# Sharing block 0's row products between the Scalar and Vector engines in the node-update stage, and reordering the Vector engine's last step

A Trainium2 kernel in raw Bass, reviewed for correctness before it was run.

## The reference

~~~python
import numpy as np
import jax
import jax.numpy as jnp
def _softmax(x, axis=-1):
    return jax.nn.softmax(x, axis=axis)
def _gelu(x):
    return jax.nn.gelu(x, approximate=True)
def _silu(x):
    return jax.nn.silu(x)
def _sigmoid(x):
    return jax.nn.sigmoid(x)
def _layernorm(x, axis=-1, eps=1e-05):
    m = jnp.mean(x, axis=axis, keepdims=True)
    v = jnp.var(x, axis=axis, keepdims=True)
    return (x - m) / jnp.sqrt(v + eps)
def _scatter_add(tgt, idx, src, axis=0):
    return tgt.at[idx].add(src)
def _segment_sum(src, seg, n):
    return jax.ops.segment_sum(src, seg, n)
kernel_name = 'mk_gnn_preln_d1_gnn_r32_729cb2'
def setup_inputs(seed: int=0):
    np.random.seed(seed)
    _w = jnp.asarray
    def _rec_inputs():
        import jax
        import jax.numpy as jnp
        _gk = jax.random.key(seed)
        x = -1.686e-05 + 1 * jax.random.normal(jax.random.fold_in(_gk, 1), (3125, 160), jnp.float32)
        src = jax.random.randint(jax.random.fold_in(_gk, 2), (50000,), 0, 3125, jnp.int32)
        dst = jnp.minimum((3125 * jax.random.uniform(jax.random.fold_in(_gk, 3), (50000,)) ** 2.0).astype(jnp.int32), 99999)
        _o = jnp.argsort(dst, stable=True)
        src = src[_o]
        dst = dst[_o]
        edge_attr_4 = 0.0007022 + 0.999661 * jax.random.normal(jax.random.fold_in(_gk, 11), (50000, 4), jnp.float32)
        node_vec1 = -0.00915711 + 0.999674 * jax.random.normal(jax.random.fold_in(_gk, 13), (3125, 1), jnp.float32)
        return (x, src, dst, edge_attr_4, node_vec1)
    x, src, dst, edge_attr_4, node_vec1 = _rec_inputs()
    def _L0_gnn_setup():
        import jax, jax.numpy as jnp
        import numpy as np
        MUL0, MUL1 = (64, 32)
        INV_SQRT3 = 1.0 / np.sqrt(3.0)
        def _split(x):
            return (x[:, :MUL0], x[:, MUL0:].reshape(x.shape[0], MUL1, 3))
        def _merge(o0, o1):
            return jnp.concatenate([o0, o1.reshape(o1.shape[0], -1)], axis=-1)
        def _tp(x0, x1, y0, y1, w000, w011, w101, w110):
            fan0 = x0.shape[1] * y0.shape[1] + x1.shape[1] * y1.shape[1]
            fan1 = x0.shape[1] * y1.shape[1] + x1.shape[1] * y0.shape[1]
            out0 = (jnp.einsum('eu,ev,uvw->ew', x0, y0, w000) + INV_SQRT3 * jnp.einsum('euk,evk,uvw->ew', x1, y1, w110)) / np.sqrt(fan0)
            out1 = (jnp.einsum('eu,evk,uvw->ewk', x0, y1, w011) + jnp.einsum('euk,ev,uvw->ewk', x1, y0, w101)) / np.sqrt(fan1)
            return (out0, out1)
        def _lin(x0, x1, w0, w1):
            return (x0 @ w0 / np.sqrt(x0.shape[1]), jnp.einsum('euk,uv->evk', x1, w1) / np.sqrt(x1.shape[1]))
        key = jax.random.key(seed)
        ks = jax.random.split(key, 20)
        N, E = (50000, 15625)
        inp = {'node_features': jax.random.normal(ks[0], (N, MUL0 + 3 * MUL1), dtype=jnp.float32), 'edge_index': jax.random.randint(ks[1], (2, E), 0, N, dtype=jnp.int64), 'edge_attr_tensor': jax.random.normal(ks[2], (E, 4), dtype=jnp.float32), 'node_attr_scalar_raw': jax.random.normal(ks[3], (N, 1), dtype=jnp.float32), 'wm000': jax.random.normal(ks[4], (MUL0, 1, MUL0), dtype=jnp.float32), 'wm011': jax.random.normal(ks[5], (MUL0, 1, MUL1), dtype=jnp.float32), 'wm101': jax.random.normal(ks[6], (MUL1, 1, MUL1), dtype=jnp.float32), 'wm110': jax.random.normal(ks[7], (MUL1, 1, MUL0), dtype=jnp.float32), 'lm0': jax.random.normal(ks[8], (MUL0, MUL0), dtype=jnp.float32), 'lm1': jax.random.normal(ks[9], (MUL1, MUL1), dtype=jnp.float32), 'wu000': jax.random.normal(ks[10], (MUL0, MUL0, MUL0), dtype=jnp.float32), 'wu011': jax.random.normal(ks[11], (MUL0, MUL1, MUL1), dtype=jnp.float32), 'wu101': jax.random.normal(ks[12], (MUL1, MUL0, MUL1), dtype=jnp.float32), 'wu110': jax.random.normal(ks[13], (MUL1, MUL1, MUL0), dtype=jnp.float32), 'lu0': jax.random.normal(ks[14], (MUL0, MUL0), dtype=jnp.float32), 'lu1': jax.random.normal(ks[15], (MUL1, MUL1), dtype=jnp.float32)}
        return inp
    _L0_gnn_all = _L0_gnn_setup()
    _L0_gnn_in = {k: v for k, v in _L0_gnn_all.items() if k in ('wm000', 'wm011', 'wm101', 'wm110', 'lm0', 'lm1', 'wu000', 'wu011', 'wu101', 'wu110', 'lu0', 'lu1')}
    del _L0_gnn_all
    return {'x': x, 'src': src, 'dst': dst, 'edge_attr_4': edge_attr_4, 'node_vec1': node_vec1, 'L0_gnn_wm000': _L0_gnn_in['wm000'], 'L0_gnn_wm011': _L0_gnn_in['wm011'], 'L0_gnn_wm101': _L0_gnn_in['wm101'], 'L0_gnn_wm110': _L0_gnn_in['wm110'], 'L0_gnn_lm0': _L0_gnn_in['lm0'], 'L0_gnn_lm1': _L0_gnn_in['lm1'], 'L0_gnn_wu000': _L0_gnn_in['wu000'], 'L0_gnn_wu011': _L0_gnn_in['wu011'], 'L0_gnn_wu101': _L0_gnn_in['wu101'], 'L0_gnn_wu110': _L0_gnn_in['wu110'], 'L0_gnn_lu0': _L0_gnn_in['lu0'], 'L0_gnn_lu1': _L0_gnn_in['lu1']}
def reference(x, src, dst, edge_attr_4, node_vec1, L0_gnn_wm000, L0_gnn_wm011, L0_gnn_wm101, L0_gnn_wm110, L0_gnn_lm0, L0_gnn_lm1, L0_gnn_wu000, L0_gnn_wu011, L0_gnn_wu101, L0_gnn_wu110, L0_gnn_lu0, L0_gnn_lu1):
    import jax
    import jax.numpy as jnp
    def _L0_gnn_ref(node_features, edge_index, edge_attr_tensor, node_attr_scalar_raw, wm000, wm011, wm101, wm110, lm0, lm1, wu000, wu011, wu101, wu110, lu0, lu1):
        import jax, jax.numpy as jnp
        import numpy as np
        MUL0, MUL1 = (64, 32)
        INV_SQRT3 = 1.0 / np.sqrt(3.0)
        def _split(x):
            return (x[:, :MUL0], x[:, MUL0:].reshape(x.shape[0], MUL1, 3))
        def _merge(o0, o1):
            return jnp.concatenate([o0, o1.reshape(o1.shape[0], -1)], axis=-1)
        def _tp(x0, x1, y0, y1, w000, w011, w101, w110):
            fan0 = x0.shape[1] * y0.shape[1] + x1.shape[1] * y1.shape[1]
            fan1 = x0.shape[1] * y1.shape[1] + x1.shape[1] * y0.shape[1]
            out0 = (jnp.einsum('eu,ev,uvw->ew', x0, y0, w000) + INV_SQRT3 * jnp.einsum('euk,evk,uvw->ew', x1, y1, w110)) / np.sqrt(fan0)
            out1 = (jnp.einsum('eu,evk,uvw->ewk', x0, y1, w011) + jnp.einsum('euk,ev,uvw->ewk', x1, y0, w101)) / np.sqrt(fan1)
            return (out0, out1)
        def _lin(x0, x1, w0, w1):
            return (x0 @ w0 / np.sqrt(x0.shape[1]), jnp.einsum('euk,uv->evk', x1, w1) / np.sqrt(x1.shape[1]))
        N = node_features.shape[0]
        row, col = (edge_index[0], edge_index[1])
        r_vec = edge_attr_tensor[:, :3]
        dist = edge_attr_tensor[:, 3:4]
        e0 = dist
        e1 = r_vec[:, None, :]
        xj0, xj1 = _split(node_features[col])
        m0, m1 = _tp(xj0, xj1, e0, e1, wm000, wm011, wm101, wm110)
        d0, d1 = _lin(xj0, xj1, lm0, lm1)
        msgs = _merge(m0 + d0, m1 + d1)
        agg = jax.ops.segment_sum(msgs, row, num_segments=N)
        a0, a1 = _split(agg)
        x0, x1 = _split(node_features)
        u0, u1 = _tp(x0, x1, a0, a1, wu000, wu011, wu101, wu110)
        ud0, ud1 = _lin(x0, x1, lu0, lu1)
        return node_features + _merge(u0 + ud0, u1 + ud1)
    edge_index = jnp.stack([src, dst])
    h = jnp.maximum(_layernorm(x, axis=-1), 0.0)
    x = x + _L0_gnn_ref(h, edge_index, edge_attr_4, node_vec1, L0_gnn_wm000, L0_gnn_wm011, L0_gnn_wm101, L0_gnn_wm110, L0_gnn_lm0, L0_gnn_lm1, L0_gnn_wu000, L0_gnn_wu011, L0_gnn_wu101, L0_gnn_wu110, L0_gnn_lu0, L0_gnn_lu1)
    return x
_drawn_inputs = setup_inputs
def setup_inputs(seed=0):
    import zlib
    import numpy as np
    out = dict(_drawn_inputs(seed))
    spreads = {}
    factors = {}
    for name, (base, spread) in spreads.items():
        noise = np.random.default_rng([zlib.crc32(name.encode()), seed]).standard_normal(out[name].shape)
        drawn = base * np.exp(spread * noise) if base else spread * noise
        out[name] = jnp.asarray(drawn.astype(out[name].dtype))
    for name, factor in factors.items():
        out[name] = (out[name] * factor).astype(out[name].dtype)
    return out
~~~

## The kernel before

This version passed the check below.

Parts that the change does not touch are left out, as marked.

~~~python
from contextlib import ExitStack
import numpy as np
import concourse.bass as bass
from concourse import mybir
def gnn_layer(nc, x, src, dst, edge_attr, wm000, wm011, wm101, wm110, lm0, lm1,
              wu000, wu011, wu101, wu110, lu0, lu1, out):
    f32, i32 = mybir.dt.float32, mybir.dt.int32
    ALU, ACT, AX = mybir.AluOpType, mybir.ActivationFunctionType, mybir.AxisListType
    N, D = x.shape
    E = src.shape[0]
    M0, M1 = lm0.shape[0], lm1.shape[0]
    V = 3 * M1
    P = 128
    NB = 25
    B = N // NB
    assert B * NB == N and B <= P and M0 + V == D
    EC = -(-E // P)
    TAIL = E - (P - 1) * EC
    assert 0 < TAIL <= EC
    SC = 17
    NSC = EC // SC
    assert NSC * SC == EC
    REC = 6
    GT = 2
    GE = GT * P
    NG = (E - NB) // GE + NB
    NSLOT = 8
    NPART = 4
    AHEAD = 3
    NT = NG * GT
    DUMP = P * NT
    NPAD = P * EC - E
    GH, GD, GR, GV = 0, D, 2 * D, 2 * D + 3 * M0
    GW = GV + M1
    HALF = GW // 2
    NCH = -(-GW // P)
    GREST = GW - (NCH - 1) * P
    MAGIC = 12582912.0
    FAN_M = M0 + M1
# ... lines 40 to 44 left out
    NC = C0 + C1
    TQ = 4
    HC = 16
    VA = M0 - 2 * HC
    NTC = NC - HC
    NQ = NTC // TQ
    assert 2 * M0 == P and NQ * TQ == NTC and VA % (2 * TQ) == 0
    h_dram = nc.dram_tensor("h_dram", (N, D), f32, kind="Internal").ap()
    t011_dram = nc.dram_tensor("t011_dram", (NB, B, M1 * M1), f32, kind="Internal").ap()
    h0t_dram = nc.dram_tensor("h0t_dram", (NB, M0, B), f32, kind="Internal").ap()
    rec_dram = nc.dram_tensor("rec_dram", (P * NT + NPAD, REC), f32, kind="Internal").ap()
    ctx = ExitStack()
    with ctx:
        def sb(name, shape, dt=f32):
            return ctx.enter_context(nc.sbuf_tensor(name, shape, dt))
        def sem(name):
            return ctx.enter_context(nc.semaphore(name))
        hx_sb = sb("hx_sb", [B, NB, D])
        G = sb("G", [P, NB, 2, HALF])
# ... lines 64 to 77 left out
        EARLY = SC
        NEXT = 4 * SC
        HB = (NB + 1) // 2
        assert (NB + 1) * (NEXT - EARLY) <= HB * EC
        ZB = -(-NT * REC // GW)
        early = ExitStack()
        def eb(name, shape, dt=f32):
            return early.enter_context(nc.sbuf_tensor(name, shape, dt))
# ... lines 86 to 110 left out
        big = early.enter_context(nc.sbuf_tensor("one_hot_blocks", [P, NB + 1, EC], f32))
        scan = early.enter_context(nc.sbuf_tensor("running_places", [P, HB, EC], f32))
        tst = scan[0:B, :, :].rearrange("p b t -> p (b t)")[:, 0:M1 * M1]
        cps_bank = early.enter_context(nc.psum_tensor("count_prefix", [P, 512], f32))
        cps = cps_bank[:, 0:2 * (NB + 1)].rearrange("p (i b) -> p i b", i=2)
        psH = early.enter_context(nc.psum_tensor("psH", [P, 512], f32))
        psL = early.enter_context(nc.psum_tensor("psL", [P, 512], f32))
        psT0 = early.enter_context(nc.psum_tensor("psT0", [P, 2, 512], f32))
        with early, nc.Block() as block:
# ... lines 120 to 220 left out
            def _(act):
                act.wait_ge(s["blocks_ready"], 1)
                act.activation(local[:, :], blk[:, :], ACT.Copy, scale=-float(B), bias=1.0).then_inc(s["local_begun"], 1)
                act.wait_ge(s["attrs_loaded"], 32)
                act.wait_ge(s["edges_loaded"], 64)
                act.wait_ge(s["rows_ready"], 1)
                def step(c0, slot, value):
                    act.wait_ge(s[f"scattered{slot}"], value) if value is not None else None
                    cols = bass.ds(c0, SC)
                    act.activation(stage_row[:, slot, :], row_f[:, cols], ACT.Copy).then_inc(s[f"staged{slot}"], 1)
# ... lines 231 to 244 left out
                def scaled(ap, c):
                    n_scaled[0] += 1
                    act.activation(ap, ap, ACT.Copy, scale=float(c)).then_inc(ws, 1)
                def scaled_rows(r0, n, c0, w, c):
                    done = 0
# ... lines 250 to 297 left out
            def _(dve):
# ... lines 299 to 304 left out
                link(dve.tensor_copy(src_f[:, :], src_i[:, :]))
                link(dve.tensor_scalar(t1[:, :], src_f[:, :], 1.0 / B, 0.5 / B - 0.5, ALU.mult, ALU.add))
                link(dve.tensor_scalar(t2[:, :], t1[:, :], MAGIC, None, ALU.add))
                link(dve.tensor_scalar(blk[:, :], t2[:, :], -MAGIC, None, ALU.add))
# ... lines 309 to 319 left out
                ceil0, ceil1, ngr, incl, first, base = (small[:, i, :] for i in range(6))
                link(dve.tensor_scalar(ceil0, cps[:, 1, :], 1.0 / GE, 0.5 - 0.5 / GE, ALU.mult, ALU.add))
                link(dve.tensor_scalar(ceil1, ceil0, MAGIC, None, ALU.add))
                link(dve.tensor_scalar(ngr, ceil1, -MAGIC, None, ALU.add))
# ... lines 324 to 326 left out
                link(dve.memset(first[:, NB:NB + 1], float(NG)))
                link(dve.scalar_tensor_tensor(base, first, float(GE), cps[:, 0, :], ALU.mult, ALU.add))
                def rank_columns(c0, c1, held):
                    w, cs = c1 - c0, slice(c0, c1)
                    places = scan[:, :, :].rearrange("p b t -> p (b t)")[:, 0:held * w].rearrange(
                        "p (b t) -> p b t", b=held)
                    for b0 in range(0, NB + 1, held):
# ... lines 334 to 340 left out
                        if c1 < EC:
                            link(dve.tensor_copy(carry[:, b0:b0 + held], places[:, :, w - 1]))
                        link(dve.tensor_tensor(big[:, b0:b0 + held, cs], big[:, b0:b0 + held, cs], places, ALU.mult))
                    link(dve.tensor_reduce(t2[:, cs], big[:, :, cs].rearrange("p b t -> p t b"), AX.X, ALU.add))
                    link(dve.tensor_scalar(src_f[:, cs], t2[:, cs], -1.0, None, ALU.add))
                    link(dve.tensor_scalar(t1[:, cs], src_f[:, cs], 1.0 / P, 0.5 / P - 0.5, ALU.mult, ALU.add))
                    link(dve.tensor_scalar(t2[:, cs], t1[:, cs], MAGIC, None, ALU.add))
                    link(dve.tensor_scalar(t1[:, cs], t2[:, cs], -MAGIC, None, ALU.add))
                    link(dve.scalar_tensor_tensor(t2[:, cs], t1[:, cs], -float(P), src_f[:, cs],
                                                  ALU.mult, ALU.add))
                    link(dve.scalar_tensor_tensor(row_f[:, cs], t2[:, cs], float(NT), t1[:, cs], ALU.mult, ALU.add))
                    link(dve.tensor_scalar(t1[:, cs], blk[:, cs], float(NB), None, ALU.is_equal))
                    link(dve.tensor_scalar(t2[:, cs], src_f[:, cs], float(DUMP - NG * GE), None, ALU.add))
                    link(dve.tensor_tensor(t2[:, cs], t2[:, cs], row_f[:, cs], ALU.subtract))
                    link(dve.tensor_tensor(t2[:, cs], t2[:, cs], t1[:, cs], ALU.mult))
                    link(dve.tensor_tensor(row_f[:, cs], row_f[:, cs], t2[:, cs], ALU.add))
                    dve.sem_inc(s["rows_ready"], 1)
# ... lines 358 to 364 left out
                def each(a):
                    return a.unsqueeze(2).broadcast_to([B, NB, D])
                link(dve.tensor_reduce(mv[:, 0, :], xv, AX.X, ALU.add))
                link(dve.tensor_scalar(mv[:, 0, :], mv[:, 0, :], 1.0 / D, None, ALU.mult))
                link(dve.tensor_tensor(xc, xv, each(mv[:, 0, :]), ALU.subtract))
                link(dve.tensor_tensor(sq, xc, xc, ALU.mult))
                link(dve.tensor_reduce(mv[:, 1, :], sq, AX.X, ALU.add))
                link(dve.tensor_scalar(mv[:, 1, :], mv[:, 1, :], 1.0 / D, 1e-5, ALU.mult, ALU.add))
                dve.sem_inc(s["var_ready"], 1)
                dve.wait_ge(s["std_ready"], 1)
                link(dve.reciprocal(mv[:, 2, :], mv[:, 3, :]))
                link(dve.tensor_tensor(sq, xc, each(mv[:, 2, :]), ALU.mult))
                link(dve.tensor_scalar(xc, sq, 0.0, None, ALU.max))
                dve.tensor_copy(h_sb[:, :, 0:M0], xc[:, :, 0:M0]).then_inc(s["h_ready"], 1)
# ... lines 379 to 381 left out
                gview = big[:, :, :].rearrange("p b t -> p (b t)")[:, 0:NB * NG].rearrange("p (b g) -> p g b", b=NB)
                link(dve.tensor_tensor(gview, gidx[:, :].unsqueeze(2).broadcast_to([P, NG, NB]),
                                       incl[:, None, 0:NB].broadcast_to([P, NG, NB]), ALU.is_ge))
                link(dve.tensor_reduce(gidx[:, :], gview, AX.X, ALU.add))
                link(dve.tensor_scalar(gblk_i[:, :], gidx[:, :], float(NB - 1), None, ALU.min))
# ... lines 387 to 406 left out
        rec = sums.enter_context(nc.sbuf_tensor("rec", [P, NSLOT, GT, REC], f32))
        Z = sums.enter_context(nc.sbuf_tensor("Z", [P, NSLOT, GT, GW], f32))
        O = sums.enter_context(nc.sbuf_tensor("O", [P, NSLOT, GT, B], f32))
        rv = sums.enter_context(nc.sbuf_tensor("rv", [P, 2, GT, 3, M1], f32))
        nodes = sums.enter_context(nc.sbuf_tensor("node_numbers", [P, B], f32))
        gp = sums.enter_context(nc.psum_tensor("G_part", [P, NPART, 2, 512], f32))
# ... lines 413 to 417 left out
        LOOPS, LEFT = divmod(NG, NSLOT)
        assert LEFT >= AHEAD and NSLOT % NPART == 0
        rec_rows = rec_dram[0:P * NT, :].rearrange("(p t) c -> p t c", p=P)
        def groups(eng, body):
# ... lines 422 to 426 left out
        with sums, nc.Block() as block:
# ... lines 428 to 448 left out
            def _(act):
                def scale_rows(g, turn, slot):
                    act.wait_ge(gathered[slot], turn * (16 * GT) + 16 * GT)
                    for j in range(GT):
                        act.activation(Z[:, slot, j, GD:GD + D], Z[:, slot, j, GH:GH + D], ACT.Copy,
                                       scale=rec[:, slot, j, 5:6]).then_inc(q["edge_products"], 1)
                        for k in range(1, 3):
                            lo = GR + k * M0
                            act.activation(Z[:, slot, j, lo:lo + M0], Z[:, slot, j, GH:GH + M0], ACT.Copy,
                                           scale=rec[:, slot, j, 2 + k:3 + k]).then_inc(q["edge_products"], 1)
                groups(act, scale_rows)
            @block.tensor
# ... lines 461 to 473 left out
            def _(dve):
# ... lines 475 to 481 left out
                def products(g, turn, slot):
# ... lines 483 to 486 left out
                    dve.wait_ge(q["G_part_ready"], g + 1)
                    dve.tensor_tensor(O[:, slot, :, :], nodes[:, None, :].broadcast_to([P, GT, B]),
                                      c[:, :, 0:1].broadcast_to([P, GT, B]), ALU.is_equal).then_inc(q["products"], 1)
                    dve.wait_ge(gathered[slot], turn * (16 * GT) + 16 * GT)
                    dve.tensor_tensor(rv[:, h, :, :, :], zs[:, :, M0:D].rearrange("p j (k u) -> p j k u", k=3),
                                      c[:, :, 2:5].unsqueeze(3).broadcast_to([P, GT, 3, M1]), ALU.mult
                                      ).then_inc(q["rv_step"], 1)
                    dve.tensor_tensor(zs[:, :, GR:GR + M0], zs[:, :, 0:M0], c[:, :, 2:3].broadcast_to([P, GT, M0]),
                                      ALU.mult).then_inc(q["products"], 1)
                    dve.wait_ge(q["rv_step"], g + 1)
                    dve.tensor_reduce(zs[:, :, GV:GW], rv[:, h, :, :, :].rearrange("p j k u -> p j u k"), AX.X, ALU.add
                                      ).then_inc(q["products"], 1)
                def block_numbers(g0, n):
                    return nc.values_load_multi_w_load_instructions(
                        gblk_i[0:1, bass.ds(g0, n)], engines=[mybir.EngineType.DVE], min_val=0, max_val=NB - 1)[1]
                for g in range(AHEAD):
# ... lines 503 to 509 left out
                at = block_numbers(LOOPS * NSLOT, LEFT)
                for slot in range(LEFT):
                    if slot + AHEAD < LEFT:
                        products(LOOPS * NSLOT + slot + AHEAD, LOOPS, slot + AHEAD)
                    add(LOOPS * NSLOT + slot, slot, at[slot])
        up = ExitStack()
        def ub(name, shape):
            return up.enter_context(nc.sbuf_tensor(name, shape, f32))
        Gs = ub("Gs", [B, 2, GW])
        hs = ub("hs", [B, 2, D])
        GT_ = ub("GT", [P, 2, NCH, B])
        a_sb = ub("agg", [B, 2, D])
        a00 = ub("a00", [B, 2, 2, M0])
        a0T = ub("a0T", [P, 2, B])
        hb = ub("hb", [P, HC, B])
        pairsT = ub("pairsT", [P, 2, HC, B])
        t011 = ub("t011", [B, 2, M1, M1])
        pairs = ub("pairs", [B, 2, NTC * P])
        q3 = ub("q3", [B, 3, M1 * M1])
        PT = ub("PT", [P, 2, TQ, B])
        sumT = ub("sumT", [P, 2, B])
        fold = ub("fold", [P, M0])
        prod = ub("prod", [B, 3, 2, M1, M1])
        vsum = ub("vsum", [B, 2, 3, M1])
        res = ub("res", [B, 2, D])
        psA = up.enter_context(nc.psum_tensor("psA", [P, 2, 512], f32))
        psO = up.enter_context(nc.psum_tensor("psO", [P, 2, 512], f32))
        psT = up.enter_context(nc.psum_tensor("psT", [P, 2, 512], f32))
        psP = up.enter_context(nc.psum_tensor("psP", [P, 2, 512], f32))
        u = {n: sem(n) for n in (
            "block_staged", "preparing", "prepared", "T101_ready", "T101_used", "products_by_vector",
            "products_by_pool", "vsum_ready", "pairs_by_vector", "pairs_by_pool", "pairs_by_scalar", "pool_step",
            "chunks_transposed", "chunks_copied", "chunks_summed", "res_ready", "res_stored",
            "hb_in", "loads_begun", "fold_made", "sums_copied", "out0_ready")}
        NPREP = 5
        out_v = out.rearrange("(b p) f -> p b f", p=B)
        PREP_AT = (0, 1, 2)
        T_AT = 3
        VP = 16
        stored = [sem("stored0"), sem("stored1")]
        t011_in = [sem("t011_in0"), sem("t011_in1")]
        hs_in = [sem("hs_in0"), sem("hs_in1")]
        def pipelined(eng, step):
            loops = (NB - 2) // 2
            with eng.Fori(0, loops) as i:
                for slot in range(2):
                    step(i * 2 + slot, slot, i * 2 + slot + 1)
            for b in range(2 * loops, NB):
                step(b, b % 2, b + 1 if b + 1 < NB else None)
        def from_second(eng, step):
            step(0, 0)
            loops = (NB - 2) // 2
            with eng.Fori(0, loops) as i:
                for n in range(2):
                    step(i * 2 + n + 1, 1 - n)
            for b in range(2 * loops + 1, NB):
                step(b, b % 2)
        def pairs_free(b):
            return 1 if isinstance(b, int) and b == 0 else b * NQ - NQ + 2
        def vectors(a, slot):
            return a[:, slot, M0:D].rearrange("p (k u) -> p k u", k=3)
        with up, nc.Block() as block:
            @block.scalar
            def _(act):
                act.sem_inc(u["chunks_copied"], 2)
                act.sem_inc(u["prepared"], 1)
                def stage(b, slot):
                    act.activation(Gs[:, slot, :], G[0:B, bass.ds(b, 1), :, :].rearrange("p b i f -> p (b i f)"),
                                   ACT.Copy).then_inc(u["block_staged"], 1)
                def prepare(b, slot, part):
                    act.wait_ge(u["preparing"], 3 * b + 1 + part)
                    def copy(dst, of):
                        act.activation(dst, of, ACT.Copy).then_inc(u["prepared"], 1)
                    if part == 0:
                        copy(GT_[:, slot, 0:4, :], psA[:, 0, 0:4 * B].rearrange("p (c n) -> p c n", c=4))
                        copy(GT_[0:GREST, slot, 4, :], psA[0:GREST, 1, 0:B])
                    elif part == 1:
                        copy(a_sb[:, slot, :], psA[0:B, 0, 0:D])
                        copy(a00[:, slot, :, :], psA[0:B, 0, None, 0:M0].broadcast_to([B, 2, M0]))
                    else:
                        copy(a0T[:, slot, :], psA[:, 1, 0:B])
                def pair(b, slot, r):
                    row = 2 * HC + r
                    act.activation(pairs[:, slot, r * M0:(r + 1) * M0], a_sb[:, slot, 0:M0], ACT.Copy,
                                   scale=hs[:, slot, row:row + 1]).then_inc(u["pairs_by_scalar"], 1)
                def all_pairs(b, slot, rows):
                    act.wait_ge(u["prepared"], NPREP * b + 4)
                    act.wait_ge(hs_in[slot], (b - slot) * 8 + 16)
                    for r in rows:
                        pair(b, slot, r)
                def step(b, slot, nxt):
                    for c in range(NQ):
                        act.wait_ge(u["chunks_transposed"], b * NQ + c + 1)
                        act.wait_ge(u["chunks_summed"], b * NQ + c + 1)
                        act.activation(PT[:, c % 2, :, :], psP[:, c % 2, 0:TQ * B].rearrange("p (c n) -> p c n", c=TQ),
                                       ACT.Copy).then_inc(u["chunks_copied"], 1)
                        if nxt is not None:
                            if c in PREP_AT:
                                prepare(nxt, 1 - slot, PREP_AT.index(c))
                            if c > 0:
                                all_pairs(nxt, 1 - slot, range(VA * (c - 1) // (NQ - 1), VA * c // (NQ - 1)))
                    if not isinstance(b, int) or b + 2 < NB:
                        stage(b + 2, slot)
                    act.wait_ge(u["chunks_summed"], b * NQ + NQ + 2)
                    act.activation(sumT[:, slot, :], psO[:, slot, 0:B], ACT.Copy).then_inc(u["sums_copied"], 1)
                for i in range(2):
                    half = slice(i * M0, (i + 1) * M0)
                    act.activation(fold[half, :], ident[half, half], ACT.Copy).then_inc(u["fold_made"], 1)
                stage(0, 0)
                for part in range(3):
                    prepare(0, 0, part)
                all_pairs(0, 0, range(VA))
                stage(1, 1)
                pipelined(act, step)
            @block.tensor
            def _(pe):
                pe.sem_inc(u["chunks_summed"], 2)
                idn = ident[0:B, 0:B]
                def prepare(b, slot, part):
                    if part == 0:
                        pe.wait_ge(u["block_staged"], b + 1)
                        pe.wait_ge(u["prepared"], NPREP * b + 1)
                        for c in range(4):
                            pe.transpose(psA[:, 0, c * B:(c + 1) * B], Gs[:, slot, c * P:(c + 1) * P], idn)
                        last = pe.transpose(psA[0:GREST, 1, 0:B], Gs[:, slot, 4 * P:GW], idn)
                    elif part == 1:
                        pe.wait_ge(u["prepared"], NPREP * b + 3)
                        for c in range(NCH):
                            k = P if c < NCH - 1 else GREST
                            last = pe.matmul(psA[0:B, 0, 0:D], GT_[0:k, slot, c, :], Wm[0:k, c, :],
                                             start=c == 0, stop=c == NCH - 1)
                    else:
                        pe.wait_ge(u["prepared"], NPREP * b + 5)
                        last = pe.transpose(psA[:, 1, 0:B], a00[:, slot, :, :].rearrange("p i v -> p (i v)"), idn)
                    last.then_inc(u["preparing"], 1)
                def first_products(b, slot):
                    pe.wait_ge(u["T101_used"], b + 1)
                    pe.wait_ge(u["prepared"], NPREP * b + 6)
                    for i in range(2):
                        last = pe.matmul(psT[0:B, i, :], a0T[0:M0, slot, :],
                                         W101[:, i * 16:(i + 1) * 16, :].rearrange("p u w -> p (u w)"),
                                         start=True, stop=True)
                    last.then_inc(u["T101_ready"], 1)
                def fold_sums(b, slot):
                    pe.wait_ge(u["sums_copied"], b + 1)
                    pe.matmul(psO[0:B, slot, P:P + M0], sumT[:, slot, :], fold[:, :], start=True, stop=True
                              ).then_inc(u["out0_ready"], 1)
                def step(b, slot):
                    nxt = b + 1 if not isinstance(b, int) or b + 1 < NB else None
                    pe.wait_ge(u["pairs_by_vector"], b + 1)
                    pe.wait_ge(u["res_ready"], 2 * b + 1)
                    chunks = iter(range(NC))
                    def sum_chunk(pairs_T, ch):
                        turn = next(chunks)
                        half = slice(turn % 2 * M0, (turn % 2 + 1) * M0)
                        return pe.matmul(psO[half, slot, 0:B], W0[:, ch, :], pairs_T,
                                         start=turn < 2, stop=turn >= NC - 2)
                    for c in range(NQ + 1):
                        if c < NQ:
                            pe.wait_ge(u["chunks_copied"], b * NQ + c + 1)
                            if 2 * TQ * c < VA:
                                pe.wait_ge(u["pairs_by_scalar"], VA * b + 2 * TQ * (c + 1))
                            else:
                                pe.wait_ge(u["pairs_by_pool"], b + 2)
                            for m in range(TQ):
                                ch = c * TQ + m
                                last = pe.transpose(psP[:, c % 2, m * B:(m + 1) * B],
                                                    pairs[:, slot, ch * P:(ch + 1) * P], idn)
                            last.then_inc(u["chunks_transposed"], 1)
                        if nxt is not None and c in PREP_AT:
                            prepare(nxt, 1 - slot, PREP_AT.index(c))
                        if nxt is not None and c == T_AT:
                            first_products(nxt, 1 - slot)
                        for ch in range(HC * c // (NQ + 1), HC * (c + 1) // (NQ + 1)):
                            sum_chunk(pairsT[:, slot, ch, :], ch)
                        if c == 1 and (not isinstance(b, int) or b > 0):
                            fold_sums(b - 1, 1 - slot)
                        if c > 0:
                            pe.wait_ge(u["chunks_copied"], b * NQ + c + 2)
                            for m in range(TQ):
                                last = sum_chunk(PT[:, (c - 1) % 2, m, :], HC + (c - 1) * TQ + m)
                            last.then_inc(u["chunks_summed"], 1)
                for part in range(3):
                    prepare(0, 0, part)
                first_products(0, 0)
                pe.wait_ge(u["fold_made"], 2)
                from_second(pe, step)
                fold_sums(NB - 1, (NB - 1) % 2)
            @block.gpsimd
            def _(pool):
                pool.sem_inc(u["pairs_by_pool"], 1)
                def make_pairs(b, slot):
                    pool.wait_ge(u["prepared"], NPREP * b + 4)
                    pool.wait_ge(hs_in[slot], (b - slot) * 8 + 16)
                    pool.wait_ge(u["chunks_summed"], pairs_free(b))
                    pool.wait_ge(u["pairs_by_pool"], b + 1)
                    a, h = a_sb[:, slot, :], hs[:, slot, :]
                    for k in range(3):
                        lo = M0 + k * M1
                        pool.tensor_tensor(q3[:, k, :].rearrange("p (u v) -> p u v", v=M1),
                                           h[:, lo:lo + M1].unsqueeze(2).broadcast_to([B, M1, M1]),
                                           a[:, None, lo:lo + M1].broadcast_to([B, M1, M1]), ALU.mult
                                           ).then_inc(u["pool_step"], 1)
                    pool.wait_ge(u["pool_step"], 4 * b + 3)
                    pool.tensor_tensor(q3[:, 0, :], q3[:, 0, :], q3[:, 1, :], ALU.add).then_inc(u["pool_step"], 1)
                    pool.wait_ge(u["pool_step"], 4 * b + 4)
                    pool.tensor_tensor(pairs[:, slot, VA * M0:NTC * P], q3[:, 0, :], q3[:, 2, :], ALU.add
                                       ).then_inc(u["pairs_by_pool"], 1)
                def products(b, slot):
                    pool.wait_ge(t011_in[slot], (b - slot) * 8 + 16)
                    pool.wait_ge(u["vsum_ready"], b + 1)
                    pool.tensor_tensor(prod[:, :, 0, 0:VP, :], t011[:, slot, None, 0:VP, :].broadcast_to([B, 3, VP, M1]),
                                       vectors(a_sb, slot)[:, :, 0:VP].unsqueeze(3).broadcast_to([B, 3, VP, M1]),
                                       ALU.mult).then_inc(u["products_by_pool"], 1)
                def step(b, slot, nxt):
                    products(b, slot)
                    if nxt is not None:
                        make_pairs(nxt, 1 - slot)
                make_pairs(0, 0)
                pipelined(pool, step)
            @block.vector
            def _(dve):
                dve.sem_inc(u["T101_used"], 1)
                dve.sem_inc(u["res_ready"], 4)
                dve.sem_inc(u["vsum_ready"], 1)
                def make_pairs(b, slot):
                    dve.wait_ge(u["prepared"], NPREP * b + 6)
                    dve.wait_ge(u["hb_in"], b * 32 + 32)
                    dve.wait_ge(u["chunks_summed"], pairs_free(b))
                    dve.tensor_tensor(pairsT[:, slot, :, :], hb[:, :, :], a0T[:, slot, None, :].broadcast_to([P, HC, B]),
                                      ALU.mult).then_inc(u["pairs_by_vector"], 1)
                def second_products(b, slot):
                    dve.wait_ge(u["T101_ready"], b + 1)
                    dve.wait_ge(hs_in[slot], (b - slot) * 8 + 16)
                    dve.wait_ge(u["vsum_ready"], b + 1)
                    dve.tensor_tensor(
                        prod[:, :, 1, :, :],
                        psT[0:B, :, :].rearrange("p i (c w) -> p (i c) w", w=M1)[:, None, :, :].broadcast_to([B, 3, M1, M1]),
                        vectors(hs, slot).unsqueeze(3).broadcast_to([B, 3, M1, M1]), ALU.mult
                    ).then_inc(u["T101_used"], 1)
                    dve.wait_ge(t011_in[slot], (b - slot) * 8 + 16)
                    n = M1 - VP
                    dve.tensor_tensor(prod[:, :, 0, VP:M1, :], t011[:, slot, None, VP:M1, :].broadcast_to([B, 3, n, M1]),
                                      vectors(a_sb, slot)[:, :, VP:M1].unsqueeze(3).broadcast_to([B, 3, n, M1]),
                                      ALU.mult).then_inc(u["products_by_vector"], 1)
                def vector_sums(b, slot):
                    dve.wait_ge(u["T101_used"], b + 2)
                    dve.wait_ge(u["products_by_vector"], b + 1)
                    dve.wait_ge(u["products_by_pool"], b + 1)
                    dve.tensor_reduce(vsum[:, slot, :, :], prod[:, :, :, :, :].rearrange("p k i c w -> p k w (i c)"),
                                      AX.X, ALU.add).then_inc(u["vsum_ready"], 1)
                def finish(b, slot):
                    at = bass.ds(b, 1)
                    dve.wait_ge(u["out0_ready"], b + 1)
                    dve.wait_ge(u["res_stored"], b + 1)
                    dve.wait_ge(u["vsum_ready"], b + 2)
                    dve.tensor_tensor(res[:, slot, None, 0:M0], psO[0:B, slot, None, P:P + M0], hx_sb[:, at, 0:M0], ALU.add
                                      ).then_inc(u["res_ready"], 1)
                    dve.tensor_tensor(res[:, slot, None, M0:D].rearrange("p b (u k) -> p b u k", k=3),
                                      vsum[:, slot, :, :].rearrange("p k u -> p u k")[:, None, :, :],
                                      hx_sb[:, at, M0:D].rearrange("p b (u k) -> p b u k", k=3), ALU.add
                                      ).then_inc(u["res_ready"], 1)
                def step(b, slot):
                    second_products(b, slot)
                    vector_sums(b, slot)
                    if not isinstance(b, int) or b > 0:
                        finish(b - 1, 1 - slot)
                    if not isinstance(b, int) or b + 1 < NB:
                        make_pairs(b + 1, 1 - slot)
                make_pairs(0, 0)
                from_second(dve, step)
                finish(NB - 1, (NB - 1) % 2)
            @block.sync
            def _(sp):
                sp.sem_inc(u["res_stored"], 2)
                def load_hb(b):
                    for i in range(2):
                        rows = h0t_dram[bass.ds(b, 1), i * HC:(i + 1) * HC, :].rearrange("b u n -> b (u n)")
                        sp.dma_start(hb[i * M0:(i + 1) * M0, :, :].rearrange("p u n -> p (u n)")[:, None, :],
                                     rows[None, :, :].broadcast_to([M0, 1, HC * B])).then_inc(u["hb_in"], 16)
                def load(b, slot):
                    sp.dma_start(hs[:, slot, None, :], h_dram.rearrange("(b p) f -> p b f", p=B)[:, bass.ds(b, 1), :]
                                 ).then_inc(hs_in[slot], 16)
                    sp.dma_start(t011[:, slot, :, :].rearrange("p v w -> p (v w)")[:, None, :],
                                 t011_dram[bass.ds(b, 1), :, :].rearrange("b p f -> p b f")
                                 ).then_inc(t011_in[slot], 16)
                def step(b, slot, nxt):
                    if not isinstance(b, int) or b + 2 < NB:
                        sp.wait_ge(u["pairs_by_vector"], b + 2)
                        sp.sem_inc(u["loads_begun"], 1)
                        load_hb(b + 2)
                        sp.wait_ge(u["pairs_by_scalar"], b * VA + VA)
                        sp.sem_inc(u["loads_begun"], 1)
                        sp.wait_ge(u["pairs_by_pool"], b + 2)
                        sp.sem_inc(u["loads_begun"], 1)
                        sp.wait_ge(u["T101_used"], b + 2)
                        sp.sem_inc(u["loads_begun"], 1)
                        sp.wait_ge(u["products_by_pool"], b + 1)
                        sp.wait_ge(u["products_by_vector"], b + 1)
                        sp.sem_inc(u["loads_begun"], 1)
                        load(b + 2, slot)
                    sp.wait_ge(u["res_ready"], 2 * b + 6)
                    sp.dma_start(out_v[:, bass.ds(b, 1), :], res[:, slot, None, :]).then_inc(stored[slot], 16)
                    sp.wait_ge(stored[slot], (b - slot) * 8 + 16)
                    sp.sem_inc(u["res_stored"], 1)
                load(0, 0)
                load_hb(0)
                load(1, 1)
                sp.wait_ge(u["pairs_by_vector"], 1)
                load_hb(1)
                pipelined(sp, step)
                sp.wait_ge(stored[0], 16 * ((NB + 1) // 2))
                sp.wait_ge(stored[1], 16 * (NB // 2))
_INS = ["x", "src", "dst", "edge_attr_4"] + ["L0_gnn_" + n for n in (
    "wm000", "wm011", "wm101", "wm110", "lm0", "lm1", "wu000", "wu011", "wu101", "wu110", "lu0", "lu1")]
def kernel(**inputs):
    import concourse.bacc as _bacc
    from concourse.bass_utils import run_bass_kernel_spmd as _run
    nc = _bacc.Bacc("TRN2", target_bir_lowering=False, num_devices=1)
    arrays, args = {}, []
    for name in _INS:
        a = np.ascontiguousarray(inputs[name])
        arrays[f"in_{name}"] = a
        args.append(nc.dram_tensor(f"in_{name}", a.shape, mybir.dt.from_np(a.dtype), kind="ExternalInput").ap())
    shape = arrays["in_x"].shape
    args.append(nc.dram_tensor("out", shape, mybir.dt.float32, kind="ExternalOutput").ap())
    gnn_layer(nc, *args)
    r = _run(nc, [arrays], core_ids=[0])
    return r.results[0]["out"]
~~~

## The change

The start of the update stage is shortened by splitting the first block's 32 row products. ScalarE makes the first `VA - VF` rows one at a time, and VectorE makes the last `VF` rows in one broadcast multiply after its own `make_pairs(0, 0)`. Both count into one semaphore, renamed `rows_paired`, so the waits in TensorE and the load queue keep their thresholds. At the tail, VectorE finishes the second-last block before it forms the last block's vector sums, which lets that store begin earlier.

~~~diff
--- before.py
+++ after.py
@@ -537,15 +537,16 @@
         psT = up.enter_context(nc.psum_tensor("psT", [P, 2, 512], f32))
         psP = up.enter_context(nc.psum_tensor("psP", [P, 2, 512], f32))
         u = {n: sem(n) for n in (
             "block_staged", "preparing", "prepared", "T101_ready", "T101_used", "products_by_vector",
-            "products_by_pool", "vsum_ready", "pairs_by_vector", "pairs_by_pool", "pairs_by_scalar", "pool_step",
+            "products_by_pool", "vsum_ready", "pairs_by_vector", "pairs_by_pool", "rows_paired", "pool_step",
             "chunks_transposed", "chunks_copied", "chunks_summed", "res_ready", "res_stored",
             "hb_in", "loads_begun", "fold_made", "sums_copied", "out0_ready")}
         NPREP = 5
         out_v = out.rearrange("(b p) f -> p b f", p=B)
         PREP_AT = (0, 1, 2)
         T_AT = 3
+        VF = 16
         VP = 16
         stored = [sem("stored0"), sem("stored1")]
         t011_in = [sem("t011_in0"), sem("t011_in1")]
         hs_in = [sem("hs_in0"), sem("hs_in1")]
@@ -590,9 +591,9 @@
                         copy(a0T[:, slot, :], psA[:, 1, 0:B])
                 def pair(b, slot, r):
                     row = 2 * HC + r
                     act.activation(pairs[:, slot, r * M0:(r + 1) * M0], a_sb[:, slot, 0:M0], ACT.Copy,
-                                   scale=hs[:, slot, row:row + 1]).then_inc(u["pairs_by_scalar"], 1)
+                                   scale=hs[:, slot, row:row + 1]).then_inc(u["rows_paired"], 1)
                 def all_pairs(b, slot, rows):
                     act.wait_ge(u["prepared"], NPREP * b + 4)
                     act.wait_ge(hs_in[slot], (b - slot) * 8 + 16)
                     for r in rows:
@@ -617,9 +618,9 @@
                     act.activation(fold[half, :], ident[half, half], ACT.Copy).then_inc(u["fold_made"], 1)
                 stage(0, 0)
                 for part in range(3):
                     prepare(0, 0, part)
-                all_pairs(0, 0, range(VA))
+                all_pairs(0, 0, range(VA - VF))
                 stage(1, 1)
                 pipelined(act, step)
             @block.tensor
             def _(pe):
@@ -667,9 +668,9 @@
                     for c in range(NQ + 1):
                         if c < NQ:
                             pe.wait_ge(u["chunks_copied"], b * NQ + c + 1)
                             if 2 * TQ * c < VA:
-                                pe.wait_ge(u["pairs_by_scalar"], VA * b + 2 * TQ * (c + 1))
+                                pe.wait_ge(u["rows_paired"], VA * b + 2 * TQ * (c + 1))
                             else:
                                 pe.wait_ge(u["pairs_by_pool"], b + 2)
                             for m in range(TQ):
                                 ch = c * TQ + m
@@ -770,14 +771,21 @@
                                       hx_sb[:, at, M0:D].rearrange("p b (u k) -> p b u k", k=3), ALU.add
                                       ).then_inc(u["res_ready"], 1)
                 def step(b, slot):
                     second_products(b, slot)
+                    if isinstance(b, int) and b == NB - 1:
+                        finish(b - 1, 1 - slot)
+                        vector_sums(b, slot)
+                        return
                     vector_sums(b, slot)
                     if not isinstance(b, int) or b > 0:
                         finish(b - 1, 1 - slot)
-                    if not isinstance(b, int) or b + 1 < NB:
-                        make_pairs(b + 1, 1 - slot)
+                    make_pairs(b + 1, 1 - slot)
                 make_pairs(0, 0)
+                dve.wait_ge(hs_in[0], 16)
+                dve.tensor_tensor(pairs[:, 0, (VA - VF) * M0:VA * M0].rearrange("p (u v) -> p u v", v=M0),
+                                  hs[:, 0, M0 - VF:M0].unsqueeze(2).broadcast_to([B, VF, M0]),
+                                  a_sb[:, 0, None, 0:M0].broadcast_to([B, VF, M0]), ALU.mult).then_inc(u["rows_paired"], VF)
                 from_second(dve, step)
                 finish(NB - 1, (NB - 1) % 2)
             @block.sync
             def _(sp):
@@ -797,9 +805,9 @@
                     if not isinstance(b, int) or b + 2 < NB:
                         sp.wait_ge(u["pairs_by_vector"], b + 2)
                         sp.sem_inc(u["loads_begun"], 1)
                         load_hb(b + 2)
-                        sp.wait_ge(u["pairs_by_scalar"], b * VA + VA)
+                        sp.wait_ge(u["rows_paired"], b * VA + VA)
                         sp.sem_inc(u["loads_begun"], 1)
                         sp.wait_ge(u["pairs_by_pool"], b + 2)
                         sp.sem_inc(u["loads_begun"], 1)
                         sp.wait_ge(u["T101_used"], b + 2)
~~~

## The check

The check is the build for the chip, then a run in the instruction-level simulator with its race detector on. The run must end, and the outputs must be finite and agree with the reference within bounds. The ways it can end:

A. it passes
B. a data race: two accesses to the same memory (SBUF, PSUM or DRAM) that nothing orders, a PSUM bank conflict among them
C. a semaphore race: a wait that different increments can meet, or an increment or clear that is not ordered with a wait and can change what the wait sees
D. deadlock or hang: instructions wait on each other for ever, whether the build finds the cycle, the simulator stops, or the run times out
E. NaN or inf turns up in an output or on the way
F. wrong values: finite, but they differ from the reference by more than the check allows
G. a read of memory that was never written or still holds another tile's data, or an access out of bounds
H. the build refuses the kernel: no space, an operand or instruction that the hardware rules do not allow, or a check of the builder such as low-precision accumulation
I. the chip stops the program with an error

## The review, before the run

The sizes are M0 = 64, HC = 16, VA = 32 and VF = 16. With M1 = 32 the chunk counts should come to NC = 40, NTC = 24 and NQ = 6; C0 and C1 are not shown.

**Values and layout of the new multiply.** ScalarE's row r uses `row = 2 * HC + r`, so rows 16..31 use columns 48..63 of `hs`. VectorE uses `hs[:, 0, M0 - VF:M0]`, the same columns, and writes `pairs[:, 0, 1024:2048]`, the same places. Shapes are [125, 16, 64] throughout, and both inputs start at partition 0. Safe.

**Inputs of the new multiply.** `a_sb` is covered by `make_pairs(0, 0)`, which waits for `prepared` >= 6; `a_sb` is complete at 4. `hs` is covered by `dve.wait_ge(hs_in[0], 16)`. Nothing used `pairs` slot 0 earlier in this block. Safe.

**Total counts.** Block 0 gives 16 increments of 1 and one of 16, which is 32. Later blocks give 32 from ScalarE alone. The thresholds `VA * b + ...` still match at block boundaries.

**`rows_paired` within block 0.** This place deserves the least trust. TensorE waits with `pe.wait_ge(u["rows_paired"], VA * b + 2 * TQ * (c + 1))`, which is 8, 16, 24 and 32. The old single producer counted rows in order, so 8 meant rows 0..7. Now VectorE's single `.then_inc(u["rows_paired"], VF)` lifts the count from 0 to 16 for rows 16..31. The wait for 8 can therefore be met with none of rows 0..7 written, and the wait for 16 with none of rows 8..15.

Something else would have to order TensorE after ScalarE's rows, or VectorE after them:
- VectorE needs `prepared` >= 6, `hb_in` and `hs_in[0]`. The last `prepared` increment comes from `copy(a0T...)`, which precedes `all_pairs(0, 0, ...)`, so the two producers run side by side.
- TensorE at c = 0 has `pairs_by_vector` >= 1, `res_ready` and `fold_made`, all available without the rows.
- `chunks_copied` starts at 2, so the waits for 1 and 2 at c = 0 and c = 1 pass at once. Only c = 2 needs a ScalarE copy that follows the rows.

So the first two quads have no other guard. The engine costs are close: sixteen ScalarE rows of 64 take roughly 3.8 µs, against about 2000 plus 1024 elements on VectorE, roughly 3.4 µs. VectorE's 16 can plausibly land while ScalarE is near row 14. Even when the timing is kind, the wait can be met by either engine's unordered increments, and `pairs` is then read without an order to its writer.

**Waits for 24 and 32.** Before TensorE passes c = 2, ScalarE can add at most 16 + 6 = 22, so 24 needs VectorE's part. By then `chunks_copied` >= 3 proves ScalarE's rows. Safe.

**The load queue.** Its wait for 32 follows `pairs_by_vector` >= 2, which comes after VectorE's multiply in program order. The remaining 16 must then be ScalarE's. Reloading `hs` slot 0 is safe.

**Last step reordered.** At b = 24, `finish(23)` needs `vsum_ready` >= 25; the count is 1 + 24. It needs `out0_ready` >= 24, which TensorE gives at c = 1 of step 24. That step needs `res_ready` >= 49 and has 4 + 46 = 50. The final `finish(24)` needs `vsum_ready` 26 and has it. `make_pairs(b + 1)` is unconditional now, but step 24 returns first. No deadlock.

**Build.** An increment of 16 on a compute instruction is unusual in this kernel. The Trainium skill's overview page lists compute semaphores as incrementing by 1, so a refusal is possible but not likely.

The fix is a separate semaphore for VectorE's part, waited for at c = 2 and 3, with ScalarE's count adjusted.

Chances: A 6%, B 15%, C 70%, D 1%, E 2%, F 1%, G 1%, H 4%, I 0%.

Forecast: C

## The result

The version failed with a semaphore race.

~~~text
SemaphoreRace: PE (I-2119) waits for semaphore $167 rows_paired >= 8, which can be met by Activation (I-1681) (incremented it to 1), Activation (I-1682) (incremented it to 2), Activation (I-1683) (incremented it to 3), Activation (I-1684) (incremented it to 4), Activation (I-1685) (incremented it to 5), Activation (I-1686) (incremented it to 6), Activation (I-1687) (incremented it to 7), Activation (I-1688) (incremented it to 8) and also by Activation (I-1681) (incremented it to 1), Activation (I-1682) (incremented it to 2), Activation (I-1683) (incremented it to 3), Activation (I-1684) (incremented it to 4), Activation (I-1685) (incremented it to 5), Activation (I-1686) (incremented it to 6), Activation (I-1687) (incremented it to 7), Activation (I-1688) (incremented it to 8), Activation (I-1689) (incremented it to 9), Activation (I-1690) (incremented it to 26), Activation (I-1691) (incremented it to 27), Activation (I-1692) (incremented it to 28), Activation (I-1693) (incremented it to 29), Activation (I-1694) (incremented it to 30), Activation (I-1695) (incremented it to 31), Activation (I-1696) (incremented it to 32): on hardware the wait may pass after either.
~~~

## The repair

A later version passed the same check. Against the failing version:

~~~diff
--- before.py
+++ after.py
@@ -40,21 +40,22 @@
     FAN0 = M0 * M0 + M1 * M1
     FAN1 = 2 * M0 * M1
     C3 = 1.0 / np.sqrt(3.0)
     C0 = M0 * M0 // P
     C1 = M1 * M1 // P
     NC = C0 + C1
     TQ = 4
     HC = 16
     VA = M0 - 2 * HC
+    VF = 16
     NTC = NC - HC
     NQ = NTC // TQ
-    assert 2 * M0 == P and NQ * TQ == NTC and VA % (2 * TQ) == 0
+    assert 2 * M0 == P and NQ * TQ == NTC and VA % (2 * TQ) == 0 and VF % (2 * TQ) == 0
     h_dram = nc.dram_tensor("h_dram", (N, D), f32, kind="Internal").ap()
     t011_dram = nc.dram_tensor("t011_dram", (NB, B, M1 * M1), f32, kind="Internal").ap()
     h0t_dram = nc.dram_tensor("h0t_dram", (NB, M0, B), f32, kind="Internal").ap()
     rec_dram = nc.dram_tensor("rec_dram", (P * NT + NPAD, REC), f32, kind="Internal").ap()
     ctx = ExitStack()
     with ctx:
         def sb(name, shape, dt=f32):
             return ctx.enter_context(nc.sbuf_tensor(name, shape, dt))
         def sem(name):
@@ -534,24 +535,24 @@
         res = ub("res", [B, 2, D])
         psA = up.enter_context(nc.psum_tensor("psA", [P, 2, 512], f32))
         psO = up.enter_context(nc.psum_tensor("psO", [P, 2, 512], f32))
         psT = up.enter_context(nc.psum_tensor("psT", [P, 2, 512], f32))
         psP = up.enter_context(nc.psum_tensor("psP", [P, 2, 512], f32))
         u = {n: sem(n) for n in (
             "block_staged", "preparing", "prepared", "T101_ready", "T101_used", "products_by_vector",
             "products_by_pool", "vsum_ready", "pairs_by_vector", "pairs_by_pool", "rows_paired", "pool_step",
             "chunks_transposed", "chunks_copied", "chunks_summed", "res_ready", "res_stored",
-            "hb_in", "loads_begun", "fold_made", "sums_copied", "out0_ready")}
+            "hb_in", "loads_begun", "fold_made", "sums_copied", "out0_ready",
+            "first_rows_paired")}
         NPREP = 5
         out_v = out.rearrange("(b p) f -> p b f", p=B)
         PREP_AT = (0, 1, 2)
         T_AT = 3
-        VF = 16
         VP = 16
         stored = [sem("stored0"), sem("stored1")]
         t011_in = [sem("t011_in0"), sem("t011_in1")]
         hs_in = [sem("hs_in0"), sem("hs_in1")]
         def pipelined(eng, step):
             loops = (NB - 2) // 2
             with eng.Fori(0, loops) as i:
                 for slot in range(2):
                     step(i * 2 + slot, slot, i * 2 + slot + 1)
@@ -568,18 +569,19 @@
         def pairs_free(b):
             return 1 if isinstance(b, int) and b == 0 else b * NQ - NQ + 2
         def vectors(a, slot):
             return a[:, slot, M0:D].rearrange("p (k u) -> p k u", k=3)
         with up, nc.Block() as block:
             @block.scalar
             def _(act):
                 act.sem_inc(u["chunks_copied"], 2)
                 act.sem_inc(u["prepared"], 1)
+                act.sem_inc(u["rows_paired"], VF)
                 def stage(b, slot):
                     act.activation(Gs[:, slot, :], G[0:B, bass.ds(b, 1), :, :].rearrange("p b i f -> p (b i f)"),
                                    ACT.Copy).then_inc(u["block_staged"], 1)
                 def prepare(b, slot, part):
                     act.wait_ge(u["preparing"], 3 * b + 1 + part)
                     def copy(dst, of):
                         act.activation(dst, of, ACT.Copy).then_inc(u["prepared"], 1)
                     if part == 0:
                         copy(GT_[:, slot, 0:4, :], psA[:, 0, 0:4 * B].rearrange("p (c n) -> p c n", c=4))
@@ -662,19 +664,24 @@
                     chunks = iter(range(NC))
                     def sum_chunk(pairs_T, ch):
                         turn = next(chunks)
                         half = slice(turn % 2 * M0, (turn % 2 + 1) * M0)
                         return pe.matmul(psO[half, slot, 0:B], W0[:, ch, :], pairs_T,
                                          start=turn < 2, stop=turn >= NC - 2)
                     for c in range(NQ + 1):
                         if c < NQ:
                             pe.wait_ge(u["chunks_copied"], b * NQ + c + 1)
-                            if 2 * TQ * c < VA:
+                            if isinstance(b, int) and b == 0 and 2 * TQ * c < VA:
+                                if 2 * TQ * c < VA - VF:
+                                    pe.wait_ge(u["rows_paired"], VF + 2 * TQ * (c + 1))
+                                else:
+                                    pe.wait_ge(u["first_rows_paired"], 1)
+                            elif 2 * TQ * c < VA:
                                 pe.wait_ge(u["rows_paired"], VA * b + 2 * TQ * (c + 1))
                             else:
                                 pe.wait_ge(u["pairs_by_pool"], b + 2)
                             for m in range(TQ):
                                 ch = c * TQ + m
                                 last = pe.transpose(psP[:, c % 2, m * B:(m + 1) * B],
                                                     pairs[:, slot, ch * P:(ch + 1) * P], idn)
                             last.then_inc(u["chunks_transposed"], 1)
                         if nxt is not None and c in PREP_AT:
@@ -778,19 +785,19 @@
                         return
                     vector_sums(b, slot)
                     if not isinstance(b, int) or b > 0:
                         finish(b - 1, 1 - slot)
                     make_pairs(b + 1, 1 - slot)
                 make_pairs(0, 0)
                 dve.wait_ge(hs_in[0], 16)
                 dve.tensor_tensor(pairs[:, 0, (VA - VF) * M0:VA * M0].rearrange("p (u v) -> p u v", v=M0),
                                   hs[:, 0, M0 - VF:M0].unsqueeze(2).broadcast_to([B, VF, M0]),
-                                  a_sb[:, 0, None, 0:M0].broadcast_to([B, VF, M0]), ALU.mult).then_inc(u["rows_paired"], VF)
+                                  a_sb[:, 0, None, 0:M0].broadcast_to([B, VF, M0]), ALU.mult).then_inc(u["first_rows_paired"], 1)
                 from_second(dve, step)
                 finish(NB - 1, (NB - 1) % 2)
             @block.sync
             def _(sp):
                 sp.sem_inc(u["res_stored"], 2)
                 def load_hb(b):
                     for i in range(2):
                         rows = h0t_dram[bass.ds(b, 1), i * HC:(i + 1) * HC, :].rearrange("b u n -> b (u n)")
                         sp.dma_start(hb[i * M0:(i + 1) * M0, :, :].rearrange("p u n -> p (u n)")[:, None, :],
~~~

## Which parts matter

Each of these was run through the same check:

- the repair without its part at lines 548 to 548 (from `VF = 16`) of the failing version: passed the check
- only the part of the repair at lines 577 to 577 (from `def stage(b, slot):`) of the failing version: failed with a data race ("RaceCondition: Single-core race (core 0) / READ(pairs) without proper synchronization with prior op WRITE(pairs) which is Activation instruction #1442, but this READ is only synchronized with Activation instructions through #1441. / Prior Instruction I-1682 : ACT Activation wait:S[hs_in0]>=16 out=[dt.float32@pairs_set:[[6144, 125], [1, 64]]] in=[dt.float32@agg_set:[[320, 125], [1, 64]], 0, dt.float32@hs_set+32:[[320, 125], [1, 1]], 0] func=ActivationFunctionType.Copy  update:S[rows_paired]++1")
- the repair without its part at lines 577 to 577 (from `def stage(b, slot):`) of the failing version: deadlocked ("DeadlockException: Deadlock detected! / simulate(): machine quiescent with 13 timeline(s) still parked — deadlock: /   core 0 I-1710: parked on SemWait { wait: SyncWait { sync_type: semaphore, id: 169, ant_name: Some("chunks_transposed"), wait_mode: sem_ge_reg, wait_value: None, wait_reg: Some("Activation_tmp_1707") }, receive_overhead_ns: 4 }")
- the repair without its part at lines 671 to 671 (from `if 2 * TQ * c < VA:`) of the failing version: failed with a data race ("RaceCondition: Single-core race (core 0) / READ(pairs) without proper synchronization with prior op WRITE(pairs) which is Activation instruction #1442, but this READ is only synchronized with Activation instructions through #1441. / Prior Instruction I-1682 : ACT Activation wait:S[hs_in0]>=16 out=[dt.float32@pairs_set:[[6144, 125], [1, 64]]] in=[dt.float32@agg_set:[[320, 125], [1, 64]], 0, dt.float32@hs_set+32:[[320, 125], [1, 1]], 0] func=ActivationFunctionType.Copy  update:S[rows_paired]++1")
- only the part of the repair at lines 49 to 51 (from `NTC = NC - HC`) of the failing version: failed with a semaphore race, as before
- only the part of the repair at lines 543 to 543 (from `"hb_in", "loads_begun", "fold_made", "sums_copied", "out0_ready")}`) of the failing version: failed with a semaphore race, as before

## Why

**The lines.** Two engines increment `rows_paired` for block 0. ScalarE runs `all_pairs(0, 0, range(VA - VF))` and adds 1 for each of rows 0 to 15. VectorE writes rows 16 to 31 in one multiply and adds 16 with `.then_inc(u["rows_paired"], VF)`. TensorE still waits with `VA * b + 2 * TQ * (c + 1)`, which is 8 at b = 0, c = 0. That wait is meant to prove rows 0 to 7.

**Why 8 no longer proves them.** The two producers can run side by side once `prepared` reaches 6, because the `a0T` copy precedes ScalarE's rows. If VectorE's increment lands first, the count goes from 0 to 16 and the wait passes with none of rows 0 to 7 written. At that point TensorE has passed only `pairs_by_vector` >= 1, `res_ready`, `fold_made`, `chunks_copied` and the waits in `prepare` and `first_products` for block 0. None of these follows the rows.

**The message.** I-1681 to I-1696 are ScalarE's sixteen increments. The count stands at 9 after I-1689 and 26 after I-1690, a step of 17. That is one ScalarE increment plus VectorE's 16, so in that run VectorE landed between ScalarE's ninth and tenth increments. The message does not name VectorE's instruction. How the tool builds its second list, which holds all sixteen ScalarE increments, is not settled.

**Which wait is exposed.** Only the wait for 8 has no other order. Later in the same c = 0 trip TensorE runs `prepare(1, 1, 0)`, which waits for `block_staged` >= 2. ScalarE gives that in `stage(1, 1)`, after its sixteen rows. The wait for 16 at c = 1 is therefore already met by ScalarE's own increments.

**The repair.** VectorE's part moves to its own semaphore, `first_rows_paired`. Every increment of `rows_paired` then comes from ScalarE in program order. `act.sem_inc(u["rows_paired"], VF)` supplies the 16 that VectorE used to add, so block 0 ends at 16 + 16 = 32 and later thresholds hold. TensorE's block 0 waits become 24 and 32 for rows 0 to 7 and 0 to 15, then `first_rows_paired` >= 1 at c = 2 and c = 3. This is a cure: each threshold now has one meaning.

The runs of parts support this:
- With only the `sem_inc`, the semaphore race gives way to a data race. The opening 16 meets the wait for 8, and the read of `pairs` is not ordered after I-1682. That instruction reads `hs_set+32`, so it is row 0.
- The repair without TensorE's new waits fails with the same data race, because 16 already exceeds 8.
- The repair without the `sem_inc` deadlocks. TensorE waits for 24 before its first `chunks_transposed` increment, and `rows_paired` stops at 16. ScalarE, past its sixteen rows, is parked on `chunks_transposed`.
- Declaring the semaphore alone leaves the race as before.

Moving `VF` and extending the assertion do nothing for the race. That part alone failed as before, and the repair that leaves the old `VF = 16` in place passed. The new order of VectorE's last step is untouched and passes. The repair without VectorE's own changed line was not run.

## On a chip

Yes, it could do harm: if VectorE's 16 arrives before ScalarE's eighth row, TensorE can transpose rows of `pairs` not yet written, and block 0's output can then be wrong; nothing in the code would report it. This rests on the code, on the message's "on hardware the wait may pass after either", and on the Trainium skill's architecture page, which says engines run in parallel and synchronise only through semaphores. No chip run is shown, and in the simulated run VectorE landed only after ScalarE's ninth row.

## The review in hindsight

The forecast and the cause were right. The deciding step was to ask what the count of 8 proves, and to answer: "The wait for 8 can therefore be met with none of rows 0..7 written". The proposed fix, a separate semaphore waited for at c = 2 and 3, is what the repair does.

One step was wrong: "So the first two quads have no other guard." It was drawn from "Only c = 2 needs a ScalarE copy that follows the rows", which speaks of `chunks_copied` alone. In the c = 0 trip TensorE also runs `prepare(nxt, 1 - slot, PREP_AT.index(c))`, whose first wait is `pe.wait_ge(u["block_staged"], b + 1)`, here 2. ScalarE reaches that increment in `stage(1, 1)`, after `all_pairs(0, 0, range(VA - VF))`. Rows 8 to 15 were therefore guarded, and only the first quad was exposed.

The timing estimate, VectorE landing near row 14, was also off: the message puts it between rows 8 and 9. The increment of 16 on a compute instruction, raised as a possible refusal, did not stop the build.

## What to carry to other kernels

When work counted by one semaphore is split between two engines, ask at every partial threshold which items the count proves; matching totals do not settle it. Where such a threshold can be met by different unordered increments, give each unordered producer its own semaphore, and wait on each where its data is read. If the old thresholds are kept by an opening increment, change the early waits with it: the runs above gave a data race with the increment and the old waits, and a deadlock with the new waits and no increment. When judging which waits are exposed, follow every wait the consumer passes first, those in helper calls included.
